# Short fifth tile of 32 tokens in the MoE expert loop, with the branch layout, tile counts and expert 1's down-weight loading reworked around it

A Trainium2 kernel in raw Bass for eight cores, reviewed for correctness before it was run.

## The reference

~~~python
import numpy as np
import jax
import jax.numpy as jnp
def _softmax(x, axis=-1):
    return jax.nn.softmax(x, axis=axis)
def _gelu(x):
    return jax.nn.gelu(x, approximate=True)
def _silu(x):
    return jax.nn.silu(x)
def _sigmoid(x):
    return jax.nn.sigmoid(x)
def _layernorm(x, axis=-1, eps=1e-5):
    m = jnp.mean(x, axis=axis, keepdims=True)
    v = jnp.var(x, axis=axis, keepdims=True)
    return (x - m) / jnp.sqrt(v + eps)
def _scatter_add(tgt, idx, src, axis=0):
    return tgt.at[idx].add(src)
def _segment_sum(src, seg, n):
    return jax.ops.segment_sum(src, seg, n)
kernel_name = 'mk_prb_d1_jaxref_1024_f3efc2'
def setup_inputs(seed: int = 0):
    np.random.seed(seed)
    _w = jnp.asarray
    def _L0_attn_setup():
        import jax, jax.numpy as jnp
        import numpy as np
        NUM_HEADS = 16
        DIM = 1024
        HARMONICS = 32
        B, L = (2, 2048)
        def holo_linear(x, basis, phase, amp):
            resonance = jnp.einsum('bli,hi->blh', x, basis)
            w = amp * jnp.cos(phase)
            return jnp.einsum('blh,oh->blo', resonance, w)
        key = jax.random.key(seed)
        ks = jax.random.split(key, 13)
        two_pi = 2.0 * np.pi
        def make_proj(k0, k1):
            basis = jax.random.normal(k0, (HARMONICS, DIM), dtype=jnp.float32)
            basis = basis / jnp.linalg.norm(basis, axis=1, keepdims=True)
            phase = jax.random.normal(k1, (DIM, HARMONICS), dtype=jnp.float32) * two_pi
            amp = jnp.ones((DIM, HARMONICS), dtype=jnp.float32) / HARMONICS
            return (basis, phase, amp)
        x = jax.random.normal(ks[0], (B, L, DIM), dtype=jnp.float32)
        bq, pq, aq = make_proj(ks[1], ks[2])
        bk, pk, ak = make_proj(ks[3], ks[4])
        bv, pv, av = make_proj(ks[5], ks[6])
        bo, po, ao = make_proj(ks[7], ks[8])
        return {'x': x, 'basis_q': bq, 'phase_q': pq, 'amp_q': aq, 'basis_k': bk, 'phase_k': pk, 'amp_k': ak, 'basis_v': bv, 'phase_v': pv, 'amp_v': av, 'basis_o': bo, 'phase_o': po, 'amp_o': ao}
    _L0_attn_in = _L0_attn_setup()
    def _L0_ffn_setup():
        import jax, jax.numpy as jnp
        import numpy as np
        B, S, D = (1, 2048, 1024)
        E, K, F = (8, 2, 1408)
        NS = 2
        SCALE = 2.5
        def _swiglu_mlp(x, wg, wu, wd):
            return jax.nn.silu(x @ wg) * (x @ wu) @ wd
        key = jax.random.key(seed)
        ks = jax.random.split(key, 8)
        s = 0.02
        return {'hidden_states': jax.random.normal(ks[0], (B, S, D), jnp.float32), 'gate_w': jax.random.normal(ks[1], (E, D), jnp.float32) * s, 'w_gate': jax.random.normal(ks[2], (E, D, F), jnp.float32) * s, 'w_up': jax.random.normal(ks[3], (E, D, F), jnp.float32) * s, 'w_down': jax.random.normal(ks[4], (E, F, D), jnp.float32) * s, 'sw_gate': jax.random.normal(ks[5], (D, F * NS), jnp.float32) * s, 'sw_up': jax.random.normal(ks[6], (D, F * NS), jnp.float32) * s, 'sw_down': jax.random.normal(ks[7], (F * NS, D), jnp.float32) * s}
    _L0_ffn_in = _L0_ffn_setup()
    _d = {
        "L0_attn_x": _L0_attn_in["x"],
        "L0_attn_basis_q": _L0_attn_in["basis_q"],
        "L0_attn_phase_q": _L0_attn_in["phase_q"],
        "L0_attn_amp_q": _L0_attn_in["amp_q"],
        "L0_attn_basis_k": _L0_attn_in["basis_k"],
        "L0_attn_phase_k": _L0_attn_in["phase_k"],
        "L0_attn_amp_k": _L0_attn_in["amp_k"],
        "L0_attn_basis_v": _L0_attn_in["basis_v"],
        "L0_attn_phase_v": _L0_attn_in["phase_v"],
        "L0_attn_amp_v": _L0_attn_in["amp_v"],
        "L0_attn_basis_o": _L0_attn_in["basis_o"],
        "L0_attn_phase_o": _L0_attn_in["phase_o"],
        "L0_attn_amp_o": _L0_attn_in["amp_o"],
        "L0_ffn_gate_w": _L0_ffn_in["gate_w"],
        "L0_ffn_w_gate": _L0_ffn_in["w_gate"],
        "L0_ffn_w_up": _L0_ffn_in["w_up"],
        "L0_ffn_w_down": _L0_ffn_in["w_down"],
        "L0_ffn_sw_gate": _L0_ffn_in["sw_gate"],
        "L0_ffn_sw_up": _L0_ffn_in["sw_up"],
        "L0_ffn_sw_down": _L0_ffn_in["sw_down"],
    }
    _x0 = _d["L0_attn_x"]
    _d["L0_attn_x"] = jax.random.normal(jax.random.fold_in(jax.random.key(seed), 1), (8, 2048, 1024), dtype=_x0.dtype)
    del _x0
    return _d
def reference(L0_attn_x, L0_attn_basis_q, L0_attn_phase_q, L0_attn_amp_q, L0_attn_basis_k, L0_attn_phase_k, L0_attn_amp_k, L0_attn_basis_v, L0_attn_phase_v, L0_attn_amp_v, L0_attn_basis_o, L0_attn_phase_o, L0_attn_amp_o, L0_ffn_gate_w, L0_ffn_w_gate, L0_ffn_w_up, L0_ffn_w_down, L0_ffn_sw_gate, L0_ffn_sw_up, L0_ffn_sw_down):
    def _L0_attn_ref(x, basis_q, phase_q, amp_q, basis_k, phase_k, amp_k, basis_v, phase_v, amp_v, basis_o, phase_o, amp_o):
        import jax, jax.numpy as jnp
        import numpy as np
        NUM_HEADS = 16
        DIM = 1024
        HARMONICS = 32
        B, L = (2, 2048)
        def holo_linear(x, basis, phase, amp):
            resonance = jnp.einsum('bli,hi->blh', x, basis)
            w = amp * jnp.cos(phase)
            return jnp.einsum('blh,oh->blo', resonance, w)
        Bsz, Ls, C = x.shape
        head_dim = C // NUM_HEADS
        scale = head_dim ** (-0.5)
        def split_heads(t):
            return t.reshape(Bsz, Ls, NUM_HEADS, head_dim).transpose(0, 2, 1, 3)
        q = split_heads(holo_linear(x, basis_q, phase_q, amp_q))
        k = split_heads(holo_linear(x, basis_k, phase_k, amp_k))
        v = split_heads(holo_linear(x, basis_v, phase_v, amp_v))
        attn = jnp.einsum('bhqd,bhkd->bhqk', q, k) * scale
        attn = jax.nn.softmax(attn, axis=-1)
        out = jnp.einsum('bhqk,bhkd->bhqd', attn, v)
        out = out.transpose(0, 2, 1, 3).reshape(Bsz, Ls, C)
        return holo_linear(out, basis_o, phase_o, amp_o)
    def _L0_ffn_ref(hidden_states, gate_w, w_gate, w_up, w_down, sw_gate, sw_up, sw_down):
        import jax, jax.numpy as jnp
        import numpy as np
        B, S, D = (1, 2048, 1024)
        E, K, F = (8, 2, 1408)
        NS = 2
        SCALE = 2.5
        def _swiglu_mlp(x, wg, wu, wd):
            return jax.nn.silu(x @ wg) * (x @ wu) @ wd
        identity = hidden_states
        x = hidden_states.reshape(-1, hidden_states.shape[-1])
        T = x.shape[0]
        logits = x.astype(jnp.float32) @ gate_w.astype(jnp.float32).T
        scores = jax.nn.softmax(logits, axis=-1)
        topk_w, topk_i = jax.lax.top_k(scores, K)
        topk_w = topk_w / (topk_w.sum(-1, keepdims=True) + 1e-20) * SCALE
        combine = jnp.zeros((T, E), jnp.float32).at[jnp.arange(T)[:, None], topk_i].set(topk_w)
        g = jax.nn.silu(jnp.einsum('td,edf->etf', x, w_gate)) * jnp.einsum('td,edf->etf', x, w_up)
        expert_out = jnp.einsum('etf,efd->etd', g, w_down)
        y = jnp.einsum('te,etd->td', combine, expert_out).astype(x.dtype)
        y = y.reshape(identity.shape)
        return y + _swiglu_mlp(identity, sw_gate, sw_up, sw_down)
    x = L0_attn_x
    xn = _layernorm(x, axis=-1)
    x = x + _L0_attn_ref(xn, L0_attn_basis_q, L0_attn_phase_q, L0_attn_amp_q, L0_attn_basis_k, L0_attn_phase_k, L0_attn_amp_k, L0_attn_basis_v, L0_attn_phase_v, L0_attn_amp_v, L0_attn_basis_o, L0_attn_phase_o, L0_attn_amp_o) + _L0_ffn_ref(xn, L0_ffn_gate_w, L0_ffn_w_gate, L0_ffn_w_up, L0_ffn_w_down, L0_ffn_sw_gate, L0_ffn_sw_up, L0_ffn_sw_down)
    return x
~~~

## The kernel before

This version passed the check below.

Parts that the change does not touch are left out, as marked.

~~~python
import numpy as np
from contextlib import ExitStack
import concourse.bass as bass
import concourse.mybir as mybir
from concourse.bass_utils import run_bass_kernel_spmd
F32 = mybir.dt.float32
BF16 = mybir.dt.bfloat16
I32 = mybir.dt.int32
AF = mybir.ActivationFunctionType
ALU = mybir.AluOpType
AX = mybir.AxisListType.X
T = 2048
D = 1024
NC8 = 8
NT = 16
NTG = 4
NHEAD = 16
HARM = 32
E = 8
NFM = 11
NMOE = E * NFM
NFS = 22
NHID = NMOE + NFS
GSZ = 4
BIG = 100.0
EPS_LN = 1e-5
TWO_PI = 6.283185307179586
HALF_PI = 1.5707963267948966
INV_2PI = 1.0 / TWO_PI
PI_LO = 3.1415925
FBLK = ((0, 512), (512, 512), (1024, 384))
MT = NT
NEAR = 5
WPIECES = 6
DIRECT = 2
CASTS = [(e, j) for e in range(DIRECT, E) for j in range(WPIECES)]
SECOND = ((0, 1), (2, 3), (4,), (5,))
NG = NHEAD // 4
KEYS = [(qb, g, kc) for qb in range(NTG) for g in range(NG) for kc in range(NT)]
NKEY = len(KEYS)
NSTEP = 2 * NKEY
NUNIT = NFS * NTG
FILL0, FILL1 = 1, 250
RK_UNIT = 4
LS_UNITS = tuple(8 + 2 * e for e in range(E))
NV = 5
WDA = 8
def blocks_done(s):
    def after(k):
        return max(0, min(4 * NUNIT, (k + 1 - FILL0) * 4 * NUNIT // (FILL1 - FILL0)))
    return after(s // 2)
def step_of(q):
    return min(s for s in range(NSTEP) if blocks_done(s) > q)
def units_at(s, part):
    return [q // 4 for q in range(blocks_done(s - 1), blocks_done(s)) if q % 4 == part]
C_BQ, C_BK, C_BV, C_BO, C_GW, C_PH, C_AM, NPAR = 0, 256, 512, 768, 1024, 1088, 2112, 3136
SEM_NAMES = (
# ... lines 58 to 71 left out
def build_nc():
    nc = bass.Bass("TRN2", target_bir_lowering=False)
    x_h = nc.dram_tensor("x", [T, D], F32, kind="ExternalInput")
    par_h = nc.dram_tensor("par", [128, NPAR], F32, kind="ExternalInput")
    w_gate_h = nc.dram_tensor("w_gate", [E, D, 1408], F32, kind="ExternalInput")
    w_up_h = nc.dram_tensor("w_up", [E, D, 1408], F32, kind="ExternalInput")
    w_down_h = nc.dram_tensor("w_down", [E, 1408, D], F32, kind="ExternalInput")
    sw_gate_h = nc.dram_tensor("sw_gate", [D, 2816], F32, kind="ExternalInput")
    sw_up_h = nc.dram_tensor("sw_up", [D, 2816], F32, kind="ExternalInput")
    sw_down_h = nc.dram_tensor("sw_down", [2816, D], F32, kind="ExternalInput")
    out_h = nc.dram_tensor("out", [T, D], F32, kind="ExternalOutput")
    xn_d = nc.dram_tensor("xn_d", [T, D], BF16, kind="Internal")
    wg_d = nc.dram_tensor("wg_d", [E, D, 1408], BF16, kind="Internal")
    wu_d = nc.dram_tensor("wu_d", [E, D, 1408], BF16, kind="Internal")
    wdn_d = nc.dram_tensor("wdn_d", [E, 1408, D], BF16, kind="Internal")
    def sb(name, shape, dtype, stack, side=None):
        if side is None:
            return stack.enter_context(nc.sbuf_tensor(name, shape, dtype))
        return stack.enter_context(nc.sbuf_tensor(name, shape, dtype, side=side))
    def pt(name, shape, dtype, stack):
        return stack.enter_context(nc.psum_tensor(name, shape, dtype))
    so = ExitStack()
    ident_bf = sb("ident_bf", [128, 128], BF16, so)
    ident_f = sb("ident_f", [128, 128], F32, so)
    onesrow = sb("onesrow", [1, 128], BF16, so)
    epsln = sb("epsln", [128, 1], F32, so)
    bias128 = sb("bias128", [128, 1], F32, so)
    triu = sb("triu", [128, 128], BF16, so)
    ones_sq = sb("ones_sq", [128, 128], BF16, so)
    ls_f = sb("ls_f", [128, MT * NV], F32, so)
    tok_f = sb("tok_f", [128, MT], F32, so)
    list_w = sb("list_w", [128, E * MT], F32, so)
    tok_idx = sb("tok_idx", [128, 128], I32, so)
    ntile = sb("ntile", [128, 8], I32, so)
    w_bd = sb("w_bd", [128, D], BF16, so)
    reso4 = sb("reso4", [128, T], BF16, so)
    st1 = ExitStack()
    w_bf = sb("w_bf", [128, 4 * 256], BF16, st1)
    w_am = sb("w_am", [32, 512], BF16, st1)
    basq = sb("basq", [128, NC8 * HARM], BF16, st1)
    bask4 = sb("bask4", [128, NC8 * 128], BF16, st1)
    baso4 = sb("baso4", [128, NC8 * 128], BF16, st1)
    rhs48 = sb("rhs48", [128, NC8 * 48], BF16, st1)
    par = sb("par_sb", [128, NPAR], F32, st1)
    iota2d = sb("iota2d", [128, 128], F32, st1)
    cw_t = sb("cw_t", [128, 1024], F32, st1)
    cw_k = sb("cw_k", [128, 1024], I32, st1)
# ... lines 119 to 216 left out
    gT = [sb(f"gT{b}", [128, 1408], BF16, st5) for b in range(2)]
    y_sb = [sb(f"y_sb{b}", [128, D], F32, st5) for b in range(2)]
    weg = [sb("weg0", [128, NC8 * 1408], BF16, st5, side="right")]
    weu = [sb("weu0", [128, NC8 * 1408], BF16, st5, side="right")]
    weg.append(sb("weg1", [128, NC8 * 1408], BF16, st5))
    weu.append(sb("weu1", [128, NC8 * 1408], BF16, st5))
    wed.append(sb("wed1", [128, NFM * D], BF16, st5))
    st5p = ExitStack()
    p_g = [pt(f"p_g{b}", [128, 512], F32, st5p) for b in range(2)]
    p_u = [pt(f"p_u{b}", [128, 512], F32, st5p) for b in range(2)]
    p_y = [pt(f"p_y{b}", [128, 512], F32, st5p) for b in range(2)]
    p_gt = pt("p_gt", [128, 1024], BF16, st5p)
    p_xt = pt("p_xt", [128, 1024], BF16, st5p)
    st5p.close()
    st5.close()
    so.close()
    def v3(th):
        return th.ap().rearrange("p (i e) -> p i e", e=8)
    def b3(th16):
        return bass.AP(th16, 0, [[16, 128], [1, 16], [0, 8]])
    def fm(th, c, tg):
        return th[:, c * T + tg * 512: c * T + tg * 512 + 512]
    def expert_tiles(eng, e, count, tile, rest):
        def at(mark):
            return f"{eng.engine.name}_e{e}_{mark}"
        tile(0)
        for t in range(1, NEAR):
            eng.br_cmp(count, t, at(f"t{t}"), at(f"r{t}"), "IS_GT")
            nc.switch_bb(at(f"t{t}"))
            tile(t)
        eng.br_cmp(count, NEAR, at("far"), at(f"r{NEAR}"), "IS_GT")
        for n in (NEAR, NEAR - 1):
            nc.switch_bb(at(f"r{n}"))
            rest(n)
            eng.br(at("join"))
        nc.switch_bb(at("join"))
        def far_tiles():
            for n in range(1, NEAR - 1):
                nc.switch_bb(at(f"r{n}"))
                rest(n)
                eng.br(at("join"))
            nc.switch_bb(at("far"))
            for t in range(NEAR, MT):
                tile(t)
                if t + 1 < MT:
                    eng.br_cmp(count, t + 1, at(f"t{t + 1}"), at(f"r{t + 1}"), "IS_GT")
                    nc.switch_bb(at(f"t{t + 1}"))
            rest(MT)
            eng.br(at("join"))
            for n in range(NEAR + 1, MT):
                nc.switch_bb(at(f"r{n}"))
                rest(n)
                eng.br(at("join"))
        return far_tiles
    def far_tail(eng, far):
        done = f"{eng.engine.name}_end"
        eng.br(done)
        for far_tiles in far:
            far_tiles()
        nc.switch_bb(done)
    def tile_counts(eng):
        regs = [eng.alloc_register(f"nt{e}_{eng.engine.name}") for e in range(E)]
        for e in range(E):
            eng.reg_load(regs[e], ntile[0:1, e:e + 1])
        return regs
    def slot_col(th, e, t, w=1):
        return th[:, (e * MT + t) * w:(e * MT + t + 1) * w]
    def weight_piece(e, j):
        b = e % 2
        kind, dst, src = weight_rows(e, j, (w_gate_h, w_up_h, w_down_h) if e < DIRECT
                                     else (wg_d, wu_d, wdn_d))
        c0, c1 = dst
        to = (weg, weu, wed)[kind][b]
        w = D if kind == 2 else 1408
        return (to.ap()[:, c0 * w:c1 * w].rearrange("p (c f) -> p c f", c=c1 - c0),
                src.rearrange("(c p) f -> p c f", p=128))
    def weight_rows(e, j, tensors):
        kind = j // 2
        c0, c1 = ((0, 4), (4, 8), (0, 4), (4, 8), (0, 6), (6, NFM))[j]
        return kind, (c0, c1), tensors[kind][e, c0 * 128:c1 * 128, :]
    def weights_there(e):
        return (("_first", "_second")[e], 32) if e < DIRECT else (str(e % 2), 32 * (e // 2))
    def wd_chunk(f):
        return (wd_a, f * D) if f < WDA else (wd_b, (f - WDA) * D)
    def tensor_program(te, S):
# ... lines 302 to 476 left out
        te.wait_ge(S["dwd"], 16)
        def x_transposes(bank, src, done):
            for c in range(NC8):
                mm = te.transpose(bank[:, c * 128:(c + 1) * 128], src[:, c * 128:(c + 1) * 128],
# ... lines 481 to 507 left out
        for e in range(E):
            b = e % 2
            k0 = e * MT
            def tile(t, e=e, k0=k0, b=b, there=weights_there(e)):
                k = k0 + t
                if t == 0:
                    te.wait_ge(S["dwg" + there[0]], there[1])
                    te.wait_ge(S["a_x0"], e + 1)
                    xT = xgT0[b]
                else:
                    te.wait_ge(S["a_x1"], 15 * e + t)
                    xT = xgT1[t % 2]
                def gate_up(blk):
                    n = 3 * k + blk
                    f0, fn = FBLK[blk]
                    if n >= 2:
                        te.wait_ge(S["a_si"], max(n - 1, 3 * k0))
                    for c in range(NC8):
                        mm = te.matmul(p_g[n % 2][:, 0:fn], xT[:, c * 128:(c + 1) * 128],
                                       weg[b][:, c * 1408 + f0:c * 1408 + f0 + fn],
                                       start=(c == 0), stop=(c == NC8 - 1))
                    mm.then_inc(S["t_g"], 1)
                    if n == 0:
                        te.wait_ge(S["v_o"], NT)
                    if n >= 2:
                        te.wait_ge(S["v_g"], max(n - 1, 3 * k0))
                    if t == 0 and blk == 0:
                        te.wait_ge(S["dwu" + there[0]], there[1])
                    for c in range(NC8):
                        mm = te.matmul(p_u[n % 2][:, 0:fn], xT[:, c * 128:(c + 1) * 128],
                                       weu[b][:, c * 1408 + f0:c * 1408 + f0 + fn],
                                       start=(c == 0), stop=(c == NC8 - 1))
                    mm.then_inc(S["t_u"], 1)
                def g_transposes(blk, bank):
                    te.wait_ge(S["v_g"], 3 * k + blk + 1)
                    f0, fn = FBLK[blk]
                    for q in range(fn // 128):
                        mm = te.transpose(bank[:, q * 128:(q + 1) * 128],
                                          g_tm[k % 2][:, f0 + q * 128:f0 + (q + 1) * 128],
                                          ident_bf[:])
                    mm.then_inc(S["t_gt"], 1)
                def down(lo, hi):
                    for f in range(lo, hi):
                        for half in range(2):
# ... lines 552 to 554 left out
                            if f == NFM - 1:
                                mm.then_inc(S["t_y"], 1)
                gate_up(0)
                gate_up(1)
                if k >= 1:
                    te.wait_ge(S["v_gt"], 3 * k)
                if t >= 1:
                    te.wait_ge(S["a_x0"], min(e + 2, E))
                g_transposes(0, p_gt)
                gate_up(2)
                if k >= 1:
                    te.wait_ge(S["a_x1"], 15 * e + t)
                g_transposes(1, p_xt)
                te.wait_ge(S["v_gt"], 3 * k + 1)
                if k >= 1:
                    te.wait_ge(S["a_y"], k)
                    te.wait_ge(S["v_y"], k)
                if t == 0:
                    te.wait_ge(S["dwd" + there[0]], there[1])
                down(0, 4)
                g_transposes(2, p_gt)
                te.wait_ge(S["v_gt"], 3 * k + 2)
                down(4, 8)
                if t + 1 < MT:
                    if t < 2:
                        te.wait_ge(S[f"d_g{t + 1}"], 16 * (e + 1))
                        x_transposes(p_xt, xgn[t + 1], S["t_x1"])
                    else:
                        te.wait_ge(S[f"d_gr{(t + 1) % 2}_{e}"], 16 * (t // 2))
                        x_transposes(p_xt, xgr[(t + 1) % 2], S["t_x1"])
                te.wait_ge(S["v_gt"], 3 * k + 3)
                if t == 0 and e + 1 < E:
                    te.wait_ge(S[f"d_g0{(e + 1) % 2}"], 16 * ((e + 1) // 2 + 1))
                    x_transposes(p_gt, xg0[(e + 1) % 2], S["t_x0"])
                down(8, NFM)
            def rest(n, e=e, k0=k0):
                te.wait_ge(S["t_y"], 2 * (k0 + n))
                if n < MT:
                    te.sem_inc(S["t_g"], 3 * (MT - n))
                    te.sem_inc(S["t_u"], 3 * (MT - n))
                    te.sem_inc(S["t_gt"], 3 * (MT - n))
                    te.sem_inc(S["t_y"], 2 * (MT - n))
                if n < MT - 1:
                    te.sem_inc(S["t_x1"], MT - 1 - n)
            far.append(expert_tiles(te, e, counts[e], tile, rest))
        far_tail(te, far)
    def vector_program(v, S):
        own = 0
        def chain(inst):
            nonlocal own
            own += 1
            inst.then_inc(S["v_self"], 1)
        v.wait_ge(S["g_iota"], 1)
        v.tensor_single_scalar(ident_bf[:], iota2d[:], 0.0, ALU.is_equal)
        v.tensor_single_scalar(ident_f[:], iota2d[:], 0.0, ALU.is_equal)
        v.memset(onesrow[:], 1.0)
        v.memset(epsln[:], EPS_LN)
        v.tensor_single_scalar(triu[:], iota2d[:], 0.0, ALU.is_gt)
        v.memset(ones_sq[:], 1.0).then_inc(S["v_const"], 1)
        def stats(i):
# ... lines 615 to 620 left out
        def rstd_nbias(i):
# ... lines 622 to 627 left out
            v.tensor_scalar(nbias[b][:], mv[b][:, 0:1], rstd[b][:], -1.0, ALU.mult,
                            ALU.mult).then_inc(S["v_nb"], 1)
        P = par[:, C_PH:C_PH + 1024]
        def cos_turns():
# ... lines 632 to 645 left out
        def cos_clamp():
# ... lines 647 to 651 left out
            v.tensor_scalar(cw_t[:], cw_t[:], PI_LO, -PI_LO, ALU.min,
                            ALU.max).then_inc(S["v_cwred"], 1)
        def cos_weights():
            v.wait_ge(S["a_sin"], 1)
            v.tensor_tensor(w_bf[:], cw_f[:], par[:, C_AM:C_AM + 1024],
                            ALU.mult).then_inc(S["v_w"], 1)
        def col(c0, n):
            return par[:, c0:c0 + NC8 * n].rearrange("p (c h) -> p c h", c=NC8)
        rhs_v = rhs48.ap().rearrange("p (c h) -> p c h", c=NC8)
        def bases():
# ... lines 662 to 672 left out
            v.tensor_copy(rhs_v[:, :, 8:16],
                          gwd.ap().rearrange("p (c h) -> p c h", c=NC8)).then_inc(S["v_params"], 1)
        def matrices_out():
            v.wait_ge(S["t_m"], 2)
# ... lines 677 to 698 left out
        for i in range(NT):
# ... lines 700 to 705 left out
            v.tensor_scalar(xnh_tm[b][:], x_tm[i % 4][:], rstd[b][:], nbias[b][:], ALU.mult,
                            ALU.add).then_inc(S["v_xnh"], 1)
            if i + 1 < NT:
                stats(i + 1)
# ... lines 710 to 735 left out
        chain(v.tensor_reduce(cm2[:, 0:1], colmax[:, 0:16], AX, ALU.max))
        v.tensor_reduce(cm2[:, 1:2], colmax[:, 16:20], AX, ALU.max).then_inc(S["v_cm"], 1)
        v.wait_ge(S["t_cm"], 1)
        chain(v.tensor_reduce(mrow[:, 0:2], p_g8[0][0:1, 0:256].rearrange("p (k t) -> p k t", k=2),
                              AX, ALU.max))
        v.wait_ge(S["v_self"], own)
        v.tensor_tensor(mval[:], mrow[:, 0:1], mrow[:, 1:2], ALU.mult).then_inc(S["v_mval"], 1)
        v.wait_ge(S["t_bb"], 1)
        v.tensor_single_scalar(bias128[:], p_g8[0][:, 256:257], -4.0,
                               ALU.mult).then_inc(S["v_bias"], 1)
        chain(v.memset(w_bd[:], 0.0))
        v.wait_ge(S["v_self"], own)
# ... lines 748 to 836 left out
        def route_ranks():
            v.wait_ge(S["t_rk"], 1)
            chain(v.tensor_copy(nrow[:], p_f[0][:, 128:136]))
            v.tensor_copy(rank[:], p_f[0][:, 0:128]).then_inc(S["v_rk"], 1)
            v.wait_ge(S["v_rk"], 1)
        def route_slots():
            v.wait_ge(S["v_self"], own)
            v.wait_ge(S["g_iota"], 3)
            chain(v.tensor_tensor(spos[:], tokid[:], rank[:], ALU.subtract))
            chain(v.tensor_single_scalar(nrow_i[:], nrow[:], 127.0, ALU.add))
            v.wait_ge(S["v_self"], own)
            chain(v.tensor_tensor(v3(spos), v3(spos),
                                  bass.AP(nrow, 0, [[8, 128], [0, 16], [1, 8]]), ALU.add))
            chain(v.tensor_single_scalar(nrow_i[:], nrow_i[:], 7, ALU.arith_shift_right))
            v.wait_ge(S["v_self"], own)
            chain(v.tensor_tensor(rank[:], rank[:], spos[:], ALU.subtract))
            v.tensor_single_scalar(ntile[:], nrow_i[:], 1, ALU.max).then_inc(S["v_nt"], 1)
            v.wait_ge(S["v_self"], own)
            chain(v.tensor_tensor(rank[:], rank[:], msk[:], ALU.mult))
            v.wait_ge(S["v_self"], own)
            chain(v.tensor_tensor(spos_i[:], spos[:], rank[:], ALU.add))
            v.wait_ge(S["v_self"], own)
            chain(v.tensor_single_scalar(stile[:], spos_i[:], 7, ALU.arith_shift_right))
            v.wait_ge(S["v_self"], own)
            chain(v.tensor_scalar(spos_i[:], spos_i[:], 127, 0, ALU.bitwise_and,
                                  ALU.logical_shift_left))
            v.wait_ge(S["v_self"], own)
            chain(v.tensor_copy(slot_lo[:], spos_i[:]))
            chain(v.tensor_copy(slot_hi[:], stile[:]))
        def build_lists(e):
            v.wait_ge(S["v_self"], own)
            chain(v.tensor_tensor(oh_j.ap().rearrange("p (i j) -> p i j", i=NT),
                                  bass.AP(iota_p, 0, [[128, 128], [0, NT], [1, MT]]),
                                  bass.AP(slot_hi, e, [[128, 128], [E, NT], [0, MT]]),
                                  ALU.is_equal))
            v.tensor_tensor(oh_p.ap().rearrange("p (i s) -> p i s", i=NT),
                            bass.AP(iota_p, 0, [[128, 128], [0, NT], [1, 128]]),
                            bass.AP(slot_lo, e, [[128, 128], [E, NT], [0, 128]]),
                            ALU.is_equal).then_inc(S["v_oh"], 1)
            v.wait_ge(S["v_self"], own)
            v.tensor_tensor(oh_v.ap().rearrange("p (i j v) -> p i j v", i=NT, j=MT),
                            bass.AP(oh_j, 0, [[NT * MT, 128], [MT, NT], [1, MT], [0, NV]]),
                            bass.AP(vals, e * NV, [[NT * E * NV, 128], [E * NV, NT], [0, MT],
                                                   [1, NV]]),
                            ALU.mult).then_inc(S["v_oh"], 1)
        def take_lists(e):
            v.wait_ge(S["t_ls"], e + 1)
# ... lines 884 to 891 left out
            v.wait_ge(S["v_self"], own)
            v.tensor_copy(tok_idx[:, e * MT:(e + 1) * MT], tok_f[:]).then_inc(S["v_idx"], 1)
            chain(v.tensor_tensor(w, w, got[:, :, 4], ALU.add))
        def swish(m):
# ... lines 896 to 899 left out
            v.scalar_tensor_tensor(hg[b][:], th[b][:], 1.0, p_f[0][:, :], ALU.add,
                                   ALU.mult).then_inc(S["v_h"], 1)
        def swiglu(m):
            b, f, tg = m % 2, m // NTG, m % NTG
            v.wait_ge(S["t_xu"], m + 1)
            v.wait_ge(S["v_h"], m + 1)
            v.scalar_tensor_tensor(
                bass.AP(g_all, (4 * tg * NFS + f) * 128, [[NFS * T, 128], [NFS * 128, 4], [1, 128]]),
                hg[b].ap().rearrange("p (i t) -> p i t", i=4), 0.5,
                p_f[1].ap().rearrange("p (i t) -> p i t", i=4), ALU.mult,
                ALU.mult).then_inc(S["v_gl"], 1)
        def take_group(n):
            v.wait_ge(S["t_pv"], NT * (n + 1))
# ... lines 913 to 922 left out
        def normalise(n):
# ... lines 924 to 926 left out
            v.tensor_tensor(qp[:, g * T + qb * 512:g * T + qb * 512 + 512], r_sb[:], rz[:],
                            ALU.mult).then_inc(S["v_rn"], 1)
        v.wait_ge(S["dxn0"], 128)
        v.wait_ge(S["dxn1"], 128)
# ... lines 931 to 954 left out
                if s == step_of(4 * LS_UNITS[e] + 1) - 6:
                    build_lists(e)
                if s == step_of(4 * LS_UNITS[e] + 1):
                    take_lists(e)
            if s < NSTEP:
                for m in units_at(s, 1):
                    swish(m)
                for m in units_at(s, 3):
                    swiglu(m)
            if s == step_of(4 * RK_UNIT) + 4:
                route_slots()
        v.wait_ge(S["v_self"], own)
        for i in range(NT):
            b = i % 2
            v.wait_ge(S["dxa"] if b == 0 else S["dxb"], 16 * (i // 2 + 1))
            if i >= 2:
                v.wait_ge(S["doa"] if b == 0 else S["dob"], 16 * (i // 2))
            v.wait_ge(S["t_dn"], i + 1)
            v.tensor_tensor(o4[b][:], x4[b][:], p_o[b][:, :], ALU.add).then_inc(S["v_o"], 1)
        counts = tile_counts(v)
        far = []
        for e in range(E):
            k0 = e * MT
            def tile(t, e=e, k0=k0):
                k = k0 + t
                def glu(blk):
                    n = 3 * k + blk
                    f0, fn = FBLK[blk]
                    v.wait_ge(S["t_u"], n + 1)
                    v.wait_ge(S["a_si"], n + 1)
                    if blk == 0 and k >= 2:
                        v.wait_ge(S["t_gt"], max(3 * (k - 1), 3 * k0))
                    v.scalar_tensor_tensor(g_tm[k % 2][:, f0:f0 + fn], silu[n % 2][:, 0:fn],
                                           list_w[:, k:k + 1],
                                           p_u[n % 2][:, 0:fn],
                                           ALU.mult, ALU.mult).then_inc(S["v_g"], 1)
                def g_copy(blk, bank):
                    f0, fn = FBLK[blk]
                    v.wait_ge(S["t_gt"], 3 * k + blk + 1)
                    if blk == 0 and k >= 2:
                        v.wait_ge(S["t_y"], max(2 * (k - 1), 2 * k0))
                    v.tensor_copy(gT[k % 2][:, f0:f0 + fn], bank[:, 0:fn]).then_inc(S["v_gt"], 1)
                glu(0)
                glu(1)
                g_copy(0, p_gt)
                glu(2)
                g_copy(1, p_xt)
                g_copy(2, p_gt)
                v.wait_ge(S["t_y"], 2 * k + 2)
                if t >= 2:
                    v.wait_ge(S[f"d_sc_{e}"], 16 * (t - 1))
                elif e >= 1:
                    v.wait_ge(S["g_scd"], e)
                v.tensor_copy(y_sb[k % 2][:, 512:1024], p_y[1][:, :]).then_inc(S["v_y"], 1)
            def rest(n, e=e, k0=k0):
                v.wait_ge(S["v_y"], k0 + n)
                if n < MT:
                    v.sem_inc(S["v_g"], 3 * (MT - n))
                    v.sem_inc(S["v_gt"], 3 * (MT - n))
                    v.sem_inc(S["v_y"], MT - n)
            far.append(expert_tiles(v, e, counts[e], tile, rest))
        far_tail(v, far)
    def scalar_program(s, S):
        s.dma_start(par[:, :], par_h[:, :]).then_inc(S["d_par"], 16)
        s.wait_ge(S["v_const"], 1)
        def evict(i):
            b = i % 2
            s.wait_ge(S["t_th"], i + 1)
            s.activation(xnh_fm.ap().rearrange("p (c t) -> p c t", c=NC8)
                         [:, :, i * 128:(i + 1) * 128],
                         p_th[b].ap().rearrange("p (c t) -> p c t", c=NC8),
                         AF.Copy).then_inc(S["a_fm"], 1)
            s.wait_ge(S["t_tl"], i + 1)
# ... lines 1028 to 1081 left out
        for tg in range(NTG):
            s.wait_ge(S["t_ro"], tg + 1)
            s.activation(reso4[:, tg * 512: tg * 512 + 512], p_pv[0][:, :],
                         AF.Copy).then_inc(S["a_ro"], 1)
        s.wait_ge(S["v_nt"], 1)
        counts = tile_counts(s)
        s.wait_ge(S["t_x0"], 1)
        s.activation(xgT0[0][:], p_gt[:, :], AF.Copy).then_inc(S["a_x0"], 1)
        far = []
        for e in range(E):
            k0 = e * MT
            def tile(t, e=e, k0=k0):
                k = k0 + t
                for blk, (f0, fn) in enumerate(FBLK):
                    n = 3 * k + blk
                    s.wait_ge(S["t_g"], n + 1)
                    if n >= 2:
                        s.wait_ge(S["v_g"], max(n - 1, 3 * k0))
                    s.activation(silu[n % 2][:, 0:fn], p_g[n % 2][:, 0:fn],
                                 AF.Silu).then_inc(S["a_si"], 1)
                if t + 1 < MT:
                    s.wait_ge(S["t_x1"], 15 * e + t + 1)
                    if k >= 1:
                        s.wait_ge(S["t_u"], 3 * k)
                    s.activation(xgT1[(t + 1) % 2][:], p_xt[:, :], AF.Copy).then_inc(S["a_x1"], 1)
                if t == 0 and e + 1 < E:
                    s.wait_ge(S["t_x0"], e + 2)
                    s.activation(xgT0[(e + 1) % 2][:], p_gt[:, :], AF.Copy).then_inc(S["a_x0"], 1)
                s.wait_ge(S["t_y"], 2 * k + 1)
                if t >= 2:
                    s.wait_ge(S[f"d_sc_{e}"], 16 * (t - 1))
                elif e >= 1:
                    s.wait_ge(S["g_scd"], e)
                s.activation(y_sb[k % 2][:, 0:512], p_y[0][:, :], AF.Copy).then_inc(S["a_y"], 1)
            def rest(n, e=e, k0=k0):
                s.wait_ge(S["a_y"], k0 + n)
                if n < MT:
                    s.sem_inc(S["a_si"], 3 * (MT - n))
                    s.sem_inc(S["a_y"], MT - n)
                if n < MT - 1:
                    s.sem_inc(S["a_x1"], MT - 1 - n)
            far.append(expert_tiles(s, e, counts[e], tile, rest))
        far_tail(s, far)
    def gpsimd_program(g, S):
        g.iota(iota2d[:, :], [[1, 128]], channel_multiplier=-1,
               allow_small_or_imprecise_dtypes=True).then_inc(S["g_iota"], 1)
        g.iota(v3(idxB_all), [[0, 16], [1, 8]], base=int(BIG), channel_multiplier=0,
               allow_small_or_imprecise_dtypes=True).then_inc(S["g_iota"], 1)
        g.iota(v3(tokid), [[128, 16], [0, 8]], channel_multiplier=1,
               allow_small_or_imprecise_dtypes=True).then_inc(S["g_iota"], 1)
        val = vals.ap().rearrange("p (i e v) -> p i e v", i=NT, e=E)
        g.iota(val[:, :, :, 0], [[0, NT], [0, E]], channel_multiplier=1,
               allow_small_or_imprecise_dtypes=True).then_inc(S["g_iota"], 1)
        g.iota(val[:, :, :, 1], [[1, NT], [0, E]], channel_multiplier=0,
# ... lines 1136 to 1138 left out
        def load_pair(p):
            b = p % 2
            for ws, src in ((ws_g[b], sw_gate_h), (ws_u[b], sw_up_h)):
                g.dma_start(ws.ap().rearrange("p (c f) -> p c f", c=NC8),
                            src[:, p * 256:(p + 1) * 256].rearrange("(c p) f -> p c f", p=128)
                            ).then_inc(S[f"dws{b}"], 16)
        def load_down(dst, f0, f1):
            g.dma_start(dst.rearrange("p (c f) -> p c f", c=f1 - f0),
                        sw_down_h[f0 * 128:f1 * 128, :].rearrange("(c p) f -> p c f", p=128)
# ... lines 1148 to 1160 left out
        def cast_piece(n):
            e, j = CASTS[n]
            kind, _, src = weight_rows(e, j, (w_gate_h, w_up_h, w_down_h))
            _, _, dst = weight_rows(e, j, (wg_d, wu_d, wdn_d))
            g.dma_start(dst, src).then_inc(S["d_cast"], 16)
        for n in range(len(CASTS)):
            m = 2 * n + 2
# ... lines 1168 to 1177 left out
        def load_piece(e, j):
            dst, src = weight_piece(e, j)
            g.dma_start(dst, src).then_inc(S[f"dw{'gud'[j // 2]}{('_first', '_second')[e]}"], 16)
        def gather(dst, e, t, done):
            g.indirect_dma_start(dst[:, :], None, xn_d[:, :],
                                 bass.IndirectOffsetOnAxis(ap=slot_col(tok_idx, e, t), axis=0)
# ... lines 1184 to 1204 left out
        for e in range(E):
            k0 = e * MT
            def load_second(t, e=e):
                if e == 0:
                    for j in SECOND[t]:
                        load_piece(1, j)
            def tile(t, e=e, k0=k0, load_second=load_second):
                k = k0 + t
                if t == 0 and e + 2 < E:
                    g.wait_ge(S["t_x0"], e + 1)
                    gather(xg0[e % 2], e + 2, 0, f"d_g0{e % 2}")
                if t in (1, 2) and e + 1 < E:
                    g.wait_ge(S["t_x1"], 15 * e + t)
                    gather(xgn[t], e + 1, t, f"d_g{t}")
                if 1 <= t and t + 2 < MT:
                    g.wait_ge(S["t_x1"], 15 * e + (t if t >= 3 else 0))
                    gather(xgr[t % 2], e, t + 2, f"d_gr{t % 2}_{e}")
                if t < len(SECOND):
                    load_second(t)
                g.wait_ge(S["a_y"], k + 1)
                g.wait_ge(S["v_y"], k + 1)
                if t >= 1:
                    g.wait_ge(S[f"d_sc_{e}"], 16 * t)
                g.indirect_dma_start(
                    out_h[:, :], bass.IndirectOffsetOnAxis(ap=slot_col(tok_idx, e, t), axis=0),
                    y_sb[k % 2][:, :], None, compute_op=ALU.add).then_inc(S[f"d_sc_{e}"], 16)
            def rest(n, e=e, k0=k0, load_second=load_second):
                for t in range(n, len(SECOND)):
                    load_second(t)
                if n <= 2 and e + 1 < E:
                    g.wait_ge(S["t_x1"], 15 * (e + 1))
                    for t in range(n, 3):
                        g.wait_ge(S[f"d_g{t}"], 16 * (e + 1))
                        gather(xgn[t], e + 1, t, f"d_g{t}")
                for b in range(2):
                    ahead = len([t for t in range(1, n) if t + 2 < MT and t % 2 == b])
                    if ahead:
                        g.wait_ge(S[f"d_gr{b}_{e}"], 16 * ahead)
                g.wait_ge(S[f"d_sc_{e}"], 16 * n)
                g.sem_inc(S["g_scd"], 1)
            far.append(expert_tiles(g, e, counts[e], tile, rest))
        far_tail(g, far)
    def sync_program(sy, S):
        for i in range(4):
            sy.dma_start(x_tm[i][:, :], x_h[i * 128:(i + 1) * 128, :]).then_inc(S[f"dx{i}"], 16)
        for i in range(NT):
            sy.wait_ge(S["v_xnh"], i + 1)
            sy.dma_start(xn_d[i * 128:(i + 1) * 128, :], xnh_tm[i % 2][:, :]
                         ).then_inc(S[f"dxn{i % 2}"], 16)
            if i + 4 < NT:
                sy.wait_ge(S["a_xn"], i + 1)
                sy.dma_start(x_tm[i % 4][:, :], x_h[(i + 4) * 128:(i + 5) * 128, :]
                             ).then_inc(S[f"dx{i % 4}"], 16)
        sy.wait_ge(S["t_xu"], NUNIT)
        for i in range(2):
            sy.dma_start(x4[i][:, :], x_h[i * 128:(i + 1) * 128, :]
                         ).then_inc(S["dxa"] if i == 0 else S["dxb"], 16)
        for i in range(NT):
            b = i % 2
            sy.wait_ge(S["v_o"], i + 1)
            if i + 2 < NT:
                sy.dma_start(x4[b][:, :], x_h[(i + 2) * 128:(i + 3) * 128, :]
                             ).then_inc(S["dxa"] if b == 0 else S["dxb"], 16)
            sy.dma_start(out_h[i * 128:(i + 1) * 128, :], o4[b][:, :]
                         ).then_inc(S["doa"] if b == 0 else S["dob"], 16)
        sy.wait_ge(S["doa"], 16 * (NT // 2))
        sy.wait_ge(S["dob"], 16 * (NT // 2))
        sy.wait_ge(S["d_cast"], 16 * len(CASTS))
        for e in range(DIRECT, E):
            sy.wait_ge(S["t_y"], 2 * MT * (e - 1))
            for j in range(WPIECES):
                dst, src = weight_piece(e, j)
                sy.dma_start(dst, src).then_inc(S[f"dw{'gud'[j // 2]}{e % 2}"], 16)
    with ExitStack() as st_sem:
        S = {nm: st_sem.enter_context(nc.semaphore(nm)) for nm in SEM_NAMES}
        with nc.Block() as block:
            block.tensor(lambda te: tensor_program(te, S))
            block.vector(lambda v: vector_program(v, S))
            block.scalar(lambda s: scalar_program(s, S))
            block.gpsimd(lambda g: gpsimd_program(g, S))
            block.sync(lambda sy: sync_program(sy, S))
    return nc
_NC_CACHE = None
def kernel(**inputs):
    global _NC_CACHE
    if _NC_CACHE is None:
        _NC_CACHE = build_nc()
# ... lines 1292 to 1321 left out
~~~

## The change

An expert that gets 513 to 544 tokens no longer pays for a full fifth tile of 128. The routing code adds 32 to that expert's tile count, and the tensor, vector, scalar and GpSimd engines then branch to a `short_tile` that spreads the 1408 hidden columns and the 1024 output columns of 32 tokens over the four 32-partition column groups of the PE array. Counts beyond the short case move to the far code. Expert 1's down weights are now cast to BF16 in DRAM beforehand and loaded from the sync queue, which relieves the GpSimd queue during expert 0.

~~~diff
--- before.py
+++ after.py
@@ -29,13 +29,15 @@
 INV_2PI = 1.0 / TWO_PI
 PI_LO = 3.1415925
 FBLK = ((0, 512), (512, 512), (1024, 384))
 MT = NT
-NEAR = 5
+LAST = 4
+SHORT = 32
+SGRP = ((0, 384), (384, 384), (768, 384), (1152, 256))
 WPIECES = 6
 DIRECT = 2
-CASTS = [(e, j) for e in range(DIRECT, E) for j in range(WPIECES)]
-SECOND = ((0, 1), (2, 3), (4,), (5,))
+CASTS = [(1, 4), (1, 5)] + [(e, j) for e in range(DIRECT, E) for j in range(WPIECES)]
+SECOND = ((0, 1), (2, 3))
 NG = NHEAD // 4
 KEYS = [(qb, g, kc) for qb in range(NTG) for g in range(NG) for kc in range(NT)]
 NKEY = len(KEYS)
 NSTEP = 2 * NKEY
@@ -102,8 +104,10 @@
     tok_f = sb("tok_f", [128, MT], F32, so)
     list_w = sb("list_w", [128, E * MT], F32, so)
     tok_idx = sb("tok_idx", [128, 128], I32, so)
     ntile = sb("ntile", [128, 8], I32, so)
+    short_f = sb("short_f", [128, 16], F32, so)
+    w4 = sb("w4", [128, E], F32, so)
     w_bd = sb("w_bd", [128, D], BF16, so)
     reso4 = sb("reso4", [128, T], BF16, so)
     st1 = ExitStack()
     w_bf = sb("w_bf", [128, 4 * 256], BF16, st1)
@@ -235,38 +239,43 @@
     def b3(th16):
         return bass.AP(th16, 0, [[16, 128], [1, 16], [0, 8]])
     def fm(th, c, tg):
         return th[:, c * T + tg * 512: c * T + tg * 512 + 512]
-    def expert_tiles(eng, e, count, tile, rest):
+    def expert_tiles(eng, e, count, tile, short_tile, rest):
         def at(mark):
             return f"{eng.engine.name}_e{e}_{mark}"
         tile(0)
-        for t in range(1, NEAR):
+        for t in range(1, LAST):
             eng.br_cmp(count, t, at(f"t{t}"), at(f"r{t}"), "IS_GT")
             nc.switch_bb(at(f"t{t}"))
             tile(t)
-        eng.br_cmp(count, NEAR, at("far"), at(f"r{NEAR}"), "IS_GT")
-        for n in (NEAR, NEAR - 1):
-            nc.switch_bb(at(f"r{n}"))
-            rest(n)
-            eng.br(at("join"))
+        eng.br_cmp(count, SHORT - 1, at("short"), at("full"), "IS_GT")
+        nc.switch_bb(at("short"))
+        short_tile()
+        rest(LAST + 1, LAST)
+        eng.br(at("join"))
+        nc.switch_bb(at("full"))
+        eng.br_cmp(count, LAST, at("far"), at(f"r{LAST}"), "IS_GT")
+        nc.switch_bb(at(f"r{LAST}"))
+        rest(LAST, LAST)
+        eng.br(at("join"))
         nc.switch_bb(at("join"))
         def far_tiles():
-            for n in range(1, NEAR - 1):
+            for n in range(1, LAST):
                 nc.switch_bb(at(f"r{n}"))
-                rest(n)
+                rest(n, n)
                 eng.br(at("join"))
             nc.switch_bb(at("far"))
-            for t in range(NEAR, MT):
+            for t in range(LAST, MT):
                 tile(t)
                 if t + 1 < MT:
                     eng.br_cmp(count, t + 1, at(f"t{t + 1}"), at(f"r{t + 1}"), "IS_GT")
                     nc.switch_bb(at(f"t{t + 1}"))
-            rest(MT)
+            rest(MT, MT)
             eng.br(at("join"))
-            for n in range(NEAR + 1, MT):
+            for n in range(LAST + 1, MT):
                 nc.switch_bb(at(f"r{n}"))
-                rest(n)
+                rest(n, n)
                 eng.br(at("join"))
         return far_tiles
     def far_tail(eng, far):
         done = f"{eng.engine.name}_end"
@@ -282,9 +291,9 @@
     def slot_col(th, e, t, w=1):
         return th[:, (e * MT + t) * w:(e * MT + t + 1) * w]
     def weight_piece(e, j):
         b = e % 2
-        kind, dst, src = weight_rows(e, j, (w_gate_h, w_up_h, w_down_h) if e < DIRECT
+        kind, dst, src = weight_rows(e, j, (w_gate_h, w_up_h, w_down_h) if (e, j) not in CASTS
                                      else (wg_d, wu_d, wdn_d))
         c0, c1 = dst
         to = (weg, weu, wed)[kind][b]
         w = D if kind == 2 else 1408
@@ -586,18 +595,64 @@
                 if t == 0 and e + 1 < E:
                     te.wait_ge(S[f"d_g0{(e + 1) % 2}"], 16 * ((e + 1) // 2 + 1))
                     x_transposes(p_gt, xg0[(e + 1) % 2], S["t_x0"])
                 down(8, NFM)
-            def rest(n, e=e, k0=k0):
+            def short_tile(e=e, k0=k0, b=b):
+                k = k0 + LAST
+                n = 3 * k
+                te.wait_ge(S["a_x1"], 15 * e + LAST)
+                xT = xgT1[LAST % 2]
+                te.wait_ge(S["a_si"], n - 1)
+                for c in range(NC8):
+                    for g, (f0, fn) in enumerate(SGRP):
+                        mm = te.matmul(p_g[n % 2][32 * g:32 * g + 32, 0:fn],
+                                       xT[:, c * 128:c * 128 + SHORT],
+                                       weg[b][:, c * 1408 + f0:c * 1408 + f0 + fn],
+                                       start=(c == 0), stop=(c == NC8 - 1))
+                mm.then_inc(S["t_g"], 1)
+                te.wait_ge(S["v_g"], n - 1)
+                for c in range(NC8):
+                    for g, (f0, fn) in enumerate(SGRP):
+                        mm = te.matmul(p_u[n % 2][32 * g:32 * g + 32, 0:fn],
+                                       xT[:, c * 128:c * 128 + SHORT],
+                                       weu[b][:, c * 1408 + f0:c * 1408 + f0 + fn],
+                                       start=(c == 0), stop=(c == NC8 - 1))
+                mm.then_inc(S["t_u"], 1)
+                te.wait_ge(S["v_gt"], n)
+                te.wait_ge(S["a_x0"], min(e + 2, E))
+                te.wait_ge(S["v_g"], n + 1)
+                for q, rows in ((0, 128), (1, 128), (2, 96)):
+                    mm = te.transpose(p_gt[:, q * 128:q * 128 + rows],
+                                      g_tm[k % 2][0:rows, q * 128:(q + 1) * 128],
+                                      ident_bf[0:rows, 0:rows])
+                mm.then_inc(S["t_gt"], 1)
+                te.wait_ge(S["v_gt"], n + 1)
+                te.wait_ge(S["a_y"], k)
+                te.wait_ge(S["v_y"], k)
+                for f in range(NFM):
+                    off = (f % 3) * 128 + 32 * (f // 3)
+                    for h in range(4):
+                        mm = te.matmul(p_y[0][32 * h:32 * h + 32, 0:256],
+                                       gT[k % 2][:, off:off + SHORT],
+                                       wed[b][:, f * D + h * 256:f * D + h * 256 + 256],
+                                       start=(f == 0), stop=(f == NFM - 1))
+                mm.then_inc(S["t_y"], 1)
+                te.wait_ge(S["t_y"], 2 * k + 1)
+                te.sem_inc(S["t_g"], 2)
+                te.sem_inc(S["t_u"], 2)
+                te.sem_inc(S["t_gt"], 2)
+                te.sem_inc(S["t_y"], 1)
+                te.sem_inc(S["t_x1"], 1)
+            def rest(n, asked, e=e, k0=k0):
                 te.wait_ge(S["t_y"], 2 * (k0 + n))
                 if n < MT:
                     te.sem_inc(S["t_g"], 3 * (MT - n))
                     te.sem_inc(S["t_u"], 3 * (MT - n))
                     te.sem_inc(S["t_gt"], 3 * (MT - n))
                     te.sem_inc(S["t_y"], 2 * (MT - n))
                 if n < MT - 1:
                     te.sem_inc(S["t_x1"], MT - 1 - n)
-            far.append(expert_tiles(te, e, counts[e], tile, rest))
+            far.append(expert_tiles(te, e, counts[e], tile, short_tile, rest))
         far_tail(te, far)
     def vector_program(v, S):
         own = 0
         def chain(inst):
@@ -849,9 +904,21 @@
                                   bass.AP(nrow, 0, [[8, 128], [0, 16], [1, 8]]), ALU.add))
             chain(v.tensor_single_scalar(nrow_i[:], nrow_i[:], 7, ALU.arith_shift_right))
             v.wait_ge(S["v_self"], own)
             chain(v.tensor_tensor(rank[:], rank[:], spos[:], ALU.subtract))
-            v.tensor_single_scalar(ntile[:], nrow_i[:], 1, ALU.max).then_inc(S["v_nt"], 1)
+            chain(v.tensor_single_scalar(nrow_i[:], nrow_i[:], 1, ALU.max))
+            chain(v.tensor_single_scalar(short_f[:, 0:8], nrow[:], 128.0 * LAST, ALU.is_gt))
+            chain(v.tensor_single_scalar(short_f[:, 8:16], nrow[:], 128.0 * LAST + SHORT + 1.0,
+                                         ALU.is_lt))
+            v.wait_ge(S["v_self"], own)
+            chain(v.tensor_tensor(short_f[:, 0:8], short_f[:, 0:8], short_f[:, 8:16], ALU.mult))
+            v.wait_ge(S["v_self"], own)
+            chain(v.tensor_copy(short_f[:, 8:16], nrow_i[:]))
+            v.wait_ge(S["v_self"], own)
+            chain(v.scalar_tensor_tensor(short_f[:, 0:8], short_f[:, 0:8], float(SHORT),
+                                         short_f[:, 8:16], ALU.mult, ALU.add))
+            v.wait_ge(S["v_self"], own)
+            v.tensor_copy(ntile[:], short_f[:, 0:8]).then_inc(S["v_nt"], 1)
             v.wait_ge(S["v_self"], own)
             chain(v.tensor_tensor(rank[:], rank[:], msk[:], ALU.mult))
             v.wait_ge(S["v_self"], own)
             chain(v.tensor_tensor(spos_i[:], spos[:], rank[:], ALU.add))
@@ -962,8 +1029,12 @@
                 for m in units_at(s, 3):
                     swiglu(m)
             if s == step_of(4 * RK_UNIT) + 4:
                 route_slots()
+        v.wait_ge(S["v_self"], own)
+        for g in range(4):
+            chain(v.tensor_copy(w4[32 * g:32 * g + 32, :],
+                                bass.AP(list_w, LAST, [[E * MT, 32], [MT, E]])))
         v.wait_ge(S["v_self"], own)
         for i in range(NT):
             b = i % 2
             v.wait_ge(S["dxa"] if b == 0 else S["dxb"], 16 * (i // 2 + 1))
@@ -1005,15 +1076,39 @@
                     v.wait_ge(S[f"d_sc_{e}"], 16 * (t - 1))
                 elif e >= 1:
                     v.wait_ge(S["g_scd"], e)
                 v.tensor_copy(y_sb[k % 2][:, 512:1024], p_y[1][:, :]).then_inc(S["v_y"], 1)
-            def rest(n, e=e, k0=k0):
+            def short_tile(e=e, k0=k0):
+                k = k0 + LAST
+                n = 3 * k
+                v.wait_ge(S["t_u"], n + 1)
+                v.wait_ge(S["a_si"], n + 1)
+                v.wait_ge(S["t_gt"], max(3 * (k - 1), 3 * k0))
+                v.scalar_tensor_tensor(g_tm[k % 2][0:96, 0:384], silu[n % 2][0:96, 0:384],
+                                       w4[0:96, e:e + 1], p_u[n % 2][0:96, 0:384],
+                                       ALU.mult, ALU.mult)
+                v.scalar_tensor_tensor(g_tm[k % 2][96:128, 0:256], silu[n % 2][96:128, 0:256],
+                                       w4[96:128, e:e + 1], p_u[n % 2][96:128, 0:256],
+                                       ALU.mult, ALU.mult).then_inc(S["v_g"], 1)
+                v.wait_ge(S["t_gt"], n + 1)
+                v.wait_ge(S["t_y"], max(2 * (k - 1), 2 * k0))
+                v.tensor_copy(gT[k % 2][:, 0:352], p_gt[:, 0:352]).then_inc(S["v_gt"], 1)
+                v.wait_ge(S["t_y"], 2 * k + 1)
+                v.wait_ge(S[f"d_sc_{e}"], 16 * (LAST - 1))
+                for h in range(4):
+                    cp = v.tensor_copy(y_sb[k % 2][0:32, h * 256:(h + 1) * 256],
+                                       p_y[0][32 * h:32 * h + 32, 0:256])
+                cp.then_inc(S["v_y"], 1)
+                v.wait_ge(S["v_y"], k + 1)
+                v.sem_inc(S["v_g"], 2)
+                v.sem_inc(S["v_gt"], 2)
+            def rest(n, asked, e=e, k0=k0):
                 v.wait_ge(S["v_y"], k0 + n)
                 if n < MT:
                     v.sem_inc(S["v_g"], 3 * (MT - n))
                     v.sem_inc(S["v_gt"], 3 * (MT - n))
                     v.sem_inc(S["v_y"], MT - n)
-            far.append(expert_tiles(v, e, counts[e], tile, rest))
+            far.append(expert_tiles(v, e, counts[e], tile, short_tile, rest))
         far_tail(v, far)
     def scalar_program(s, S):
         s.dma_start(par[:, :], par_h[:, :]).then_inc(S["d_par"], 16)
         s.wait_ge(S["v_const"], 1)
@@ -1112,16 +1207,28 @@
                     s.wait_ge(S[f"d_sc_{e}"], 16 * (t - 1))
                 elif e >= 1:
                     s.wait_ge(S["g_scd"], e)
                 s.activation(y_sb[k % 2][:, 0:512], p_y[0][:, :], AF.Copy).then_inc(S["a_y"], 1)
-            def rest(n, e=e, k0=k0):
+            def short_tile(e=e, k0=k0):
+                k = k0 + LAST
+                n = 3 * k
+                s.wait_ge(S["t_g"], n + 1)
+                s.wait_ge(S["v_g"], n - 1)
+                s.activation(silu[n % 2][0:96, 0:384], p_g[n % 2][0:96, 0:384], AF.Silu)
+                s.activation(silu[n % 2][96:128, 0:256], p_g[n % 2][96:128, 0:256],
+                             AF.Silu).then_inc(S["a_si"], 1)
+                s.wait_ge(S["a_si"], n + 1)
+                s.sem_inc(S["a_si"], 2)
+                s.sem_inc(S["a_x1"], 1)
+                s.sem_inc(S["a_y"], 1)
+            def rest(n, asked, e=e, k0=k0):
                 s.wait_ge(S["a_y"], k0 + n)
                 if n < MT:
                     s.sem_inc(S["a_si"], 3 * (MT - n))
                     s.sem_inc(S["a_y"], MT - n)
                 if n < MT - 1:
                     s.sem_inc(S["a_x1"], MT - 1 - n)
-            far.append(expert_tiles(s, e, counts[e], tile, rest))
+            far.append(expert_tiles(s, e, counts[e], tile, short_tile, rest))
         far_tail(s, far)
     def gpsimd_program(g, S):
         g.iota(iota2d[:, :], [[1, 128]], channel_multiplier=-1,
                allow_small_or_imprecise_dtypes=True).then_inc(S["g_iota"], 1)
@@ -1227,23 +1334,32 @@
                     g.wait_ge(S[f"d_sc_{e}"], 16 * t)
                 g.indirect_dma_start(
                     out_h[:, :], bass.IndirectOffsetOnAxis(ap=slot_col(tok_idx, e, t), axis=0),
                     y_sb[k % 2][:, :], None, compute_op=ALU.add).then_inc(S[f"d_sc_{e}"], 16)
-            def rest(n, e=e, k0=k0, load_second=load_second):
+            def short_tile(e=e, k0=k0):
+                k = k0 + LAST
+                g.wait_ge(S["v_y"], k + 1)
+                g.wait_ge(S[f"d_sc_{e}"], 16 * LAST)
+                g.indirect_dma_start(
+                    out_h[:, :], bass.IndirectOffsetOnAxis(
+                        ap=tok_idx[0:SHORT, e * MT + LAST:e * MT + LAST + 1], axis=0),
+                    y_sb[k % 2][0:SHORT, :], None,
+                    compute_op=ALU.add).then_inc(S[f"d_sc_{e}"], 16)
+            def rest(n, asked, e=e, k0=k0, load_second=load_second):
                 for t in range(n, len(SECOND)):
                     load_second(t)
                 if n <= 2 and e + 1 < E:
                     g.wait_ge(S["t_x1"], 15 * (e + 1))
                     for t in range(n, 3):
                         g.wait_ge(S[f"d_g{t}"], 16 * (e + 1))
                         gather(xgn[t], e + 1, t, f"d_g{t}")
                 for b in range(2):
-                    ahead = len([t for t in range(1, n) if t + 2 < MT and t % 2 == b])
+                    ahead = len([t for t in range(1, asked) if t + 2 < MT and t % 2 == b])
                     if ahead:
                         g.wait_ge(S[f"d_gr{b}_{e}"], 16 * ahead)
                 g.wait_ge(S[f"d_sc_{e}"], 16 * n)
                 g.sem_inc(S["g_scd"], 1)
-            far.append(expert_tiles(g, e, counts[e], tile, rest))
+            far.append(expert_tiles(g, e, counts[e], tile, short_tile, rest))
         far_tail(g, far)
     def sync_program(sy, S):
         for i in range(4):
             sy.dma_start(x_tm[i][:, :], x_h[i * 128:(i + 1) * 128, :]).then_inc(S[f"dx{i}"], 16)
@@ -1269,8 +1385,11 @@
                          ).then_inc(S["doa"] if b == 0 else S["dob"], 16)
         sy.wait_ge(S["doa"], 16 * (NT // 2))
         sy.wait_ge(S["dob"], 16 * (NT // 2))
         sy.wait_ge(S["d_cast"], 16 * len(CASTS))
+        for j in (4, 5):
+            dst, src = weight_piece(1, j)
+            sy.dma_start(dst, src).then_inc(S["dwd_second"], 16)
         for e in range(DIRECT, E):
             sy.wait_ge(S["t_y"], 2 * MT * (e - 1))
             for j in range(WPIECES):
                 dst, src = weight_piece(e, j)
~~~

## The check

The check is the build for the chip, then a run in the instruction-level simulator with its race detector on. The run must end, and the outputs must be finite and agree with the reference within bounds. The ways it can end:

A. it passes
B. a data race: two accesses to the same memory (SBUF, PSUM or DRAM) that nothing orders, a PSUM bank conflict among them
C. a semaphore race: a wait that different increments can meet, or an increment or clear that is not ordered with a wait and can change what the wait sees
D. deadlock or hang: instructions wait on each other for ever, whether the build finds the cycle, the simulator stops, or the run times out
E. NaN or inf turns up in an output or on the way
F. wrong values: finite, but they differ from the reference by more than the check allows
G. a read of memory that was never written or still holds another tile's data, or an access out of bounds
H. the build refuses the kernel: no space, an operand or instruction that the hardware rules do not allow, or a check of the builder such as low-precision accumulation
I. the chip stops the program with an error

## The review, before the run

The main risk is the semaphore arithmetic on the short path, so that was counted first. With `k = k0 + 4` and `n = 3k`, tiles 0 to 3 run, then `short_tile`, then `rest(5, 4)`.

**Totals per expert**
- `t_g`, `t_u`, `t_gt`, `a_si`, `v_g`, `v_gt`: 12 from the tiles, 1 + 2 from the short tile, 33 from `rest`, giving 48.
- `t_y`: 8 + (1 + 1) + 22 = 32.
- `a_y`, `v_y`: 4 + 1 + 11 = 16.
- `t_x1`, `a_x1`: 4 + 1 + 10 = 15.
- `d_sc_e`: five scatters make 80, and `rest` waits for `16 * n` = 80.
- `d_gr`: the short tile issues no gather, so `asked` = 4 gives waits of 16 and 32. These match the gathers issued at t=2 and at t=1,3.

Each `sem_inc` follows a wait for that engine's last short instruction (`t_y` 2k+1, `a_si` n+1, `v_y` k+1). No earlier engine increment can be outstanding.

**PSUM**
- `p_g[n % 2]` is rewritten after `a_si` n-1, and `p_u` after `v_g` n-1.
- `p_gt` is rewritten after `v_gt` n and `a_x0`.
- `p_y[0]` is rewritten after both `a_y` k and `v_y` k.
- Scalar raises `a_y` early, but vector reads `p_y[0]` here. The next expert's `down` also waits for `v_y`, which follows the four copies.
- The four interleaved groups share a bank but lie in separate quadrants. The Trainium skill's PSUM page says `first_mm` clears only the written quadrants of the bank, so `start=(c == 0)` for one group does not clear another.

**SBUF reuse**
- `g_tm` is guarded by `t_gt` 3(k-1), `gT` by `t_y` 2(k-1), and `silu` by `v_g` n-1.
- `y_sb[0]` is guarded by `d_sc_e` 48. The next expert's writes to it wait for `g_scd`, raised after `d_sc_e` reaches 80.
- `xgT1[0]` gets tile 4 at `a_x1` 15e+4. `p_xt` is not touched by the short tile.

**Layout**
- Row 32g+p of `g_tm` holds hidden columns 384g onward. After transposition, chunk f = 3g+q lies at 128q+32g, which is `off = (f % 3) * 128 + 32 * (f // 3)`.
- Chunk 10 gives 224. Chunk 11 does not exist, and the third transpose takes 96 rows. Thus nothing unwritten is read, and the `0:352` copy covers exactly the written columns.
- Rows 32 to 127 of `y_sb` are not scattered.

**Routing**
- Unselected tokens take slots after the selected ones, so the list is a permutation. With at most 544 selected, every selected token of tile 4 is in partitions 0 to 31, and the fillers are distinct tokens of weight 0.
- `short_f` is 1 for 513 to 544, so the count becomes 37. It passes `t` = 1, 2, 3 and then exceeds 31. A count of 5 goes to `far`, then `r5`.
- Every dependent step on `short_f` has a `v_self` wait. `w4` is built after the last `list_w` write and waited for.
- The three SBUF operands of each quadrant-3 vector instruction start at partition 96.

**Expert 1's down weights**
- `(e, j) not in CASTS` selects `wdn_d` for (1,4) and (1,5). Sync reads it after `d_cast` reaches 16·38.
- Two DMAs give `dwd_second` 32, the value the tensor engine awaits.
- `wed1` may reuse memory from earlier phases. Sync has by then waited for `v_o` 16, `doa` and `dob`, which follow the last shared-expert matmul and the output stores.
- The cast loop now reaches m = 76, below 88 units.

**Least trusted**
- The matmuls into partitions `32 * g:32 * g + 32`, including 96, pass no explicit tile position. The attention code appears to accumulate four heads in one bank the same way, but those lines are not shown.
- The 96 extra bytes per partition in `so` could matter only if an earlier phase is already full.
- The body of the cast loop is also hidden.

Chances: A 0.80, B 0.04, C 0.02, D 0.03, E 0.01, F 0.03, G 0.01, H 0.05, I 0.01

Forecast: A

## The result

The version passed the check. It also gave the right result on a Trainium2 chip.

## Why

The version passed and gave the right result on a Trainium2 chip. No earlier try and no run with a part left out is shown, so what follows rests on the code.

**Semaphore totals.** After four full tiles, `k = k0 + 4` and `n = 3k`. The short tile raises `t_g`, `t_u`, `t_gt`, `a_si`, `v_g` and `v_gt` by 1 and then by 2, and `rest(LAST + 1, LAST)` adds 33. That makes 12 + 3 + 33 = 48, the same as sixteen tiles. `t_y` reaches 8 + 2 + 22 = 32, `a_y` and `v_y` reach 16, and `t_x1` and `a_x1` reach 15. Each bulk increment follows a wait on that engine's own last work, such as `te.wait_ge(S["t_y"], 2 * k + 1)`. The next expert can therefore use its fixed thresholds.

**Two numbers in `rest`.** The short tile scatters but gathers nothing, so the scatter count `n` is 5 and `asked` is 4. With `asked` = 4, `d_gr0` is awaited at 16 (the gather of t=2) and `d_gr1` at 32 (t=1 and t=3). Had the loop kept `range(1, n)` with n = 5, t=4 would count too. GpSimd would wait for 32 on `d_gr0`, which one gather raises only to 16, and would hang (not run).

**Four groups in one bank.** The loops put `c` outside and `g` inside, so four accumulations are open at once in `p_g`, and likewise in `p_u` and `p_y[0]`. They write `32 * g:32 * g + 32`, one quadrant each. The Trainium skill's PSUM page says a starting matmul clears the written-bits of its bank only on the quadrants it writes. Groups narrow enough to sit side by side in columns of one quadrant would not be safe in this order: the later starts would clear the earlier groups' bits, and their c=0 terms would be overwritten (not run).

**Layout.** Hidden chunk f = 3g + q sits after the transposes at 128q + 32g, which is `off = (f % 3) * 128 + 32 * (f // 3)`. The last chunk, 10, ends at column 256, and the largest end is chunk 8's at 352, so `gT[k % 2][:, 0:352]` covers all of them. The token weights must follow the same spread. `w4` copies rows 0 to 31 of each expert's tile 4 column into all four quadrants. Using `list_w[:, k:k + 1]` unchanged would scale rows 32 to 127 by other tokens' weights (not run).

**Buffer reuse.** `k` is even, so the short tile uses `y_sb[0]`, last scattered by tile 2. `v.wait_ge(S[f"d_sc_{e}"], 16 * (LAST - 1))` waits for 48, the third scatter. Scalar raises `a_y` early, but it no longer reads `p_y[0]` there. The next expert's `down` also waits for `v_y`, which comes after the four vector copies.

**Dispatch.** The flag is 1 for 513 to 544 tokens and turns the count 5 into 37. Ordinary counts stop at 16, so `SHORT - 1` = 31 separates the two without overlap. A plain 5 goes through `full` to `far` and then `r5`.

**Expert 1's down weights.** `CASTS` has 38 entries, and sync waits for `16 * len(CASTS)` before reading `wdn_d`. Its two loads give `dwd_second` the 32 that the tensor engine awaits.

**Not settled.** The token counts per expert are not shown. The evidence does not say how many experts took the short path, or whether the far path ran. The old users of the memory under `wed1` and the body of the cast loop are in lines left out; apart from the waits printed in the sync program, the clean run is the evidence for them.

## On a chip

A simulator pass leaves open whether silicon keeps four interleaved accumulations in one bank apart; the skill page on PSUM reports groups in different quadrants as independent on trn2. The chip run with the right result agrees, as far as its token counts led it through `short_tile`, which is not shown.

## The review in hindsight

The review chose A, and the result bears it out. The deciding step was the count of the semaphores that the short path raises, above all the line that the short tile issues no gather, "so `asked` = 4 gives waits of 16 and 32". That is the one exit where `n` and `asked` differ.

The second deciding step was placing the four groups in separate quadrants and tying that to `start=(c == 0)`.

One remark is weaker than it sounds. "Thus nothing unwritten is read" credits the 96-row third transpose. Yet tile 2 of the same expert had already filled `g_tm[0]`, and the copy stops at column 352. With 128 rows the extra block would have been stale but finite and never used. The 96 rows are tidy rather than load-bearing.

The review did not point out that a pass would say little about the short path if no expert drew 513 to 544 tokens in the run.

## What to carry to other kernels

When a shortened trip is added to a loop whose semaphores use fixed totals, add up each semaphore along every exit and compare it with the full trip count. Ask separately how many gathers, scatters and tiles that exit performed, because one shared number may no longer serve all of them. When several accumulations, each with its own start, are open in one PSUM bank, check that each has its own 32-partition quadrant, since a start clears the written-bits of the bank over every quadrant it writes.
